# A change to a kernel

A Trainium2 kernel in raw Bass. Each change is traced through the code before it is run; then its result is given, and at the end why.

## The inputs

From the reference program:

~~~python
kernel_name = 'mk_seq_postln_d1_jaxref_r4_5e6651'
_drawn_inputs = setup_inputs
def setup_inputs(seed: int=0):
    np.random.seed(seed)
    _w = jnp.asarray
    def _L0_attn_setup():
        import math
        import jax, jax.numpy as jnp
        import numpy as np
        B, S, DIM, HEADS = (1, 512, 256, 16)
        HEAD_DIM = DIM // HEADS
        key = jax.random.key(seed)
        ks = jax.random.split(key, 6)
        scale = DIM ** (-0.5)
        x = jax.random.normal(ks[0], (B, S, DIM), jnp.float32)
        wq = jax.random.normal(ks[1], (DIM, DIM), jnp.float32) * scale
        wk = jax.random.normal(ks[2], (DIM, DIM), jnp.float32) * scale
        wv = jax.random.normal(ks[3], (DIM, DIM), jnp.float32) * scale
        wo = jax.random.normal(ks[4], (DIM, DIM), jnp.float32) * scale
        pope_bias = -jax.random.uniform(ks[5], (HEADS, HEAD_DIM), jnp.float32) * 3.0
        return {'x': x, 'wq': wq, 'wk': wk, 'wv': wv, 'wo': wo, 'pope_bias': pope_bias}
    _L0_attn_in = _L0_attn_setup()
    def _L0_ffn_setup():
        import math
        import jax, jax.numpy as jnp
        import numpy as np
        D_MODEL = 256
        D_HIDDEN = 1024
        N_EXPERTS = 8
        TOP_K = 2
        CAPACITY_FACTOR = 1.25
        key = jax.random.key(seed)
        ks = jax.random.split(key, 8)
        s = 0.02
        x = jax.random.normal(ks[0], (4, 512, D_MODEL), dtype=jnp.float32)
        router_w = jax.random.normal(ks[1], (D_MODEL, N_EXPERTS), dtype=jnp.float32) * s
        router_b = jnp.zeros((N_EXPERTS,), dtype=jnp.float32)
        w1 = jax.random.normal(ks[2], (N_EXPERTS, D_MODEL, D_HIDDEN), dtype=jnp.float32) * s
        b1 = jnp.zeros((N_EXPERTS, D_HIDDEN), dtype=jnp.float32)
        w2 = jax.random.normal(ks[3], (N_EXPERTS, D_HIDDEN, D_MODEL), dtype=jnp.float32) * s
        b2 = jnp.zeros((N_EXPERTS, D_MODEL), dtype=jnp.float32)
        return {'x': x, 'router_w': router_w, 'router_b': router_b, 'w1': w1, 'b1': b1, 'w2': w2, 'b2': b2}
    _L0_ffn_in = _L0_ffn_setup()
    _d = {'L0_attn_x': _L0_attn_in['x'], 'L0_attn_wq': _L0_attn_in['wq'], 'L0_attn_wk': _L0_attn_in['wk'], 'L0_attn_wv': _L0_attn_in['wv'], 'L0_attn_wo': _L0_attn_in['wo'], 'L0_attn_pope_bias': _L0_attn_in['pope_bias'], 'L0_ffn_router_w': _L0_ffn_in['router_w'], 'L0_ffn_router_b': _L0_ffn_in['router_b'], 'L0_ffn_w1': _L0_ffn_in['w1'], 'L0_ffn_b1': _L0_ffn_in['b1'], 'L0_ffn_w2': _L0_ffn_in['w2'], 'L0_ffn_b2': _L0_ffn_in['b2']}
    _x0 = _d['L0_attn_x']
    _d['L0_attn_x'] = jax.random.normal(jax.random.fold_in(jax.random.key(seed), 1), (4, 1024, 256), dtype=_x0.dtype)
    del _x0
    return _d
def setup_inputs(seed=0):
    import zlib
    import numpy as np
    out = dict(_drawn_inputs(seed))
    spreads = {'L0_ffn_router_b': (0.0, 0.473), 'L0_ffn_b1': (0.0, 0.8), 'L0_ffn_b2': (0.0, 0.4)}
    factors = {}
    for name, (base, spread) in spreads.items():
        noise = np.random.default_rng([zlib.crc32(name.encode()), seed]).standard_normal(out[name].shape)
        drawn = base * np.exp(spread * noise) if base else spread * noise
        out[name] = jnp.asarray(drawn.astype(out[name].dtype))
    for name, factor in factors.items():
        out[name] = (out[name] * factor).astype(out[name].dtype)
    return out
~~~

## The kernel

This version passes the check below. Parts that the changes do not touch are left out, as marked.

~~~python
from contextlib import ExitStack
import concourse.bass as bass
from concourse import mybir
F32 = mybir.dt.float32
F32R = mybir.dt.float32r
BF16 = mybir.dt.bfloat16
I32 = mybir.dt.int32
ALU = mybir.AluOpType
ACT = mybir.ActivationFunctionType
AX = mybir.AxisListType
P = 128
BATCH, SEQ, DIM, HEADS = 4, 1024, 256, 16
HD = DIM // HEADS
EXPERTS, HIDDEN = 8, 1024
TOKENS = BATCH * SEQ
CAP = -(-TOKENS * 5 // (EXPERTS * 4))
SLOTS = EXPERTS * CAP
EPS = 1e-5
PI = 3.1415927410125732
KC = DIM // P
TB = SEQ // P
GH = 4
GROUPS = HEADS // GH
HALF = SEQ // 2
# ... lines 25 to 30 left out
ST = CAP // P
HK = HIDDEN // P
# ... lines 33 to 35 left out
WIDE = TOKEN + 1
# ... lines 37 to 61 left out
    for u, (b, t0, t1) in enumerate(UNITS):
# ... lines 63 to 75 left out
UNITS = [(b, 0, TB) for b in range(BATCH - 1)] + [(BATCH - 1, 0, TB // 2), (BATCH - 1, TB // 2, TB)]
# ... lines 77 to 82 left out
def build(nc, x_d, xT_d, wq_d, wk_d, wv_d, wo_d, bias_d, wr_d, br_d, w1_d, b1_d, w2_d, b2_d,
# ... lines 84 to 87 left out
    number, n = {}, 0
# ... lines 89 to 92 left out
    split_d = nc.dram_tensor("split_scratch", (2, BATCH, 2, HEADS, 2 * HD, SEQ), F32).ap()
    disp_d = nc.dram_tensor("dispatched", (SLOTS, WIDE), F32).ap()
    sum_d = nc.dram_tensor("sum_scratch", (TOKENS + CAP, DIM), F32).ap()
    with ExitStack() as both:
        sb2 = lambda name, shape, dt=F32: both.enter_context(nc.sbuf_tensor(name, shape, dt))
        ident = sb2("ident", [P, P])
        area_k = sb2("area_k", [P, KC * 2 * SEQ])
        area_q = sb2("area_q", [P, 2, 2, SEQ], F32R)
        area_s = sb2("area_s", [P, 2 * 2 * 2 * HALF], F32R)
# ... lines 102 to 108 stand in the diff
    raw1 = area_k[:, 0:KC * HIDDEN].rearrange("p (k n) -> p k n", k=KC)
    raw2 = area_k[:, KC * HIDDEN:].rearrange("p (k n) -> p k n", k=HK)
    w1s = area_s[:].rearrange("p (s k n) -> p s k n", s=2, k=KC)
    w2s = area_q[:].rearrange("p s a n -> p s (a n)").rearrange("p s (k n) -> p s k n", k=HK)
# ... lines 113 to 119 stand in the diff
        area_k, area_q, area_s = areas
        qtrig = sb("qtrig", [P, 2, SEQ])[:]
        ktrig = area_k[:].rearrange("p (k t n) -> p k t n", k=KC, t=2)
        raw1, raw2, w1s, w2s = weight_views(areas)
# ... lines 124 to 158 left out
        onorm = sb("onorm", [P, HALF])
        aTs = [sb(f"aT{i}", [P, KC, SEQ]) for i in range(2)]
# ... lines 161 to 167 stand in the diff
        mask = sb("mask", [P, TB, EXPERTS], BF16)
        before = sb("before", [P, EXPERTS], BF16)
        scatter_idx = sb("scatter_idx", [P, 2, TB], I32)
# ... lines 171 to 176 left out
        s_bias, s_krow = sem("s_bias"), sem("s_krow")
# ... lines 178 to 187 left out
        s_actchain = sem("s_actchain")
        s_angle, s_sin = sem("s_angle"), sem("s_sin")
        s_full, s_free = sem("s_misc_full"), sem("s_misc_free")
# ... lines 191 to 198 left out
        s_ofree, s_norm, s_aT, s_last = sem("s_ofree"), sem("s_onorm"), sem("s_aT"), sem("s_last_tile")
        s_scaled, s_cross = sem("s_scaled"), [sem(f"s_cross{n}") for n in range(2)]
# ... lines 201 to 206 stand in the diff
        block = ctx.enter_context(nc.Block(no_gpsimd_drain=True))
        early = sum(len(jobs.get(s, ())) for s in range(first, 0))
        late = sum(len(jobs.get(s, ())) for s in range(first, NSTEP + 1))
        banks = [misc, *(b[:, n, :] for b in spsum for n in range(2))]
        def bank(job):
            n = number[job]
            if n < early:
                kind, _, i = (*job, 0)[:3]
# ... lines 215 to 239 left out
        rows_ready = [0]
        for u, (_, t0, t1) in enumerate(UNITS):
            rows_ready.append(rows_ready[-1] + ((t1 - t0) // 2 if "pairs" in TAIL[u] else 1))
        def pairs_at(s):
            return [(u, i) for u, (b, t0, t1) in enumerate(UNITS) for i in range((t1 - t0) // 2)
                    if "pairs" in TAIL[u] and s == STEPS * GROUPS * (b + 1) + TAIL[u]["pairs"][i]]
# ... lines 246 to 266 left out
        def store(eng, c, i):
            b, ct, qk, half = c // KC, c % KC, i % 2, i // 2
# ... lines 269 to 282 left out
        def _(sp):
# ... lines 284 to 345 left out
            def gather_heads(blk):
# ... lines 347 to 349 left out
                if b >= 2 and blk % (2 * GROUPS) == 0:
                    sp.wait_ge(s_full, number["tile", b - 2, TB - 1] + 1)
# ... lines 352 to 359 left out
            for grp in range(NG):
# ... lines 361 to 370 left out
                if grp % GROUPS == 0 and b < BATCH - 1:
                    sp.wait_ge(s_full, number["qk", 2 * b + 1, 3] + 1)
                    sp.dma_start(xT, xT_d[b + 1]).then_inc(s_xT, 16)
                if grp % GROUPS == 1 and b:
# ... lines 375 to 377 left out
                    sp.dma_start(ress[b % 2][:, :, 0:DIM], x_d[b]).then_inc(s_res, 16)
                if grp == NG - 1:
                    sp.wait_ge(s_hi, NG * 2)
                    sp.dma_start(raw1, w1_d[0].rearrange("(k p) n -> p k n", p=P)).then_inc(s_w0, 16)
                    sp.dma_start(raw2, w2_d[0].rearrange("(k p) n -> p k n", p=P)).then_inc(s_w0, 16)
                gather_heads(2 * grp)
# ... lines 384 to 390 stand in the diff
            for i in range(2):
# ... lines 392 to 405 left out
            def split_rest(c, i):
# ... lines 407 to 409 left out
                pool.wait_ge(s_full, number["norms", c - 1] + 1)
                pool.tensor_tensor(square[:, i], raw[:], raw[:], ALU.mult).then_inc(s_square, 1)
                pool.wait_ge(s_hi, u + 1)
                pool.tensor_tensor(split[u % 2][:, 1], embs[u % 2][:], split[u % 2][:, 0].bitcast(F32),
                                   ALU.subtract).then_inc(s_split, 1)
                store(pool, c, i)
            def save(u):
                if UNITS[u][0] < BATCH - 1:
                    write_x1(pool, u, s_x1d)
                pool.wait_ge(s_x1, rows_ready[u + 1])
                pool.wait_ge(s_idx, 2 * u + (2 if UNITS[u][0] < BATCH - 1 else 1))
                pool.wait_ge(s_zero, 32)
            def scatter_rows(u, t, k):
                pool.indirect_dma_start(
                    disp_d, bass.IndirectOffsetOnAxis(ap=scatter_idx[:, k, t:t + 1], axis=0),
                    ress[UNITS[u][0] % 2][:, t, :], None, bounds_check=SLOTS - 1,
                    oob_is_err=False).then_inc(s_scat, 16)
            def scatters_at(u, t):
                b, t0, t1 = UNITS[u]
# ... lines 429 to 434 stand in the diff
                        pool.wait_ge(s_idx, 2 * u + 2)
                    for t in tiles:
                        scatter_rows(u, t, k)
            def normalise(blk):
                if blk:
                    pool.wait_ge(s_aT, 16 * GH * blk)
                pool.wait_ge(s_sums, 2 * blk + 2)
                pool.tensor_tensor(onorm[:], oraw[:], oden[:], ALU.mult).then_inc(s_norm, 1)
# ... lines 443 to 445 left out
            for s in range(last + 1):
                for u in splits_at(s):
                    split_rest(u // 4, u % 4)
                if s == 12:
# ... lines 450 to 455 stand in the diff
                        save(u)
                    if b == BATCH - 1 and t == 0:
                        scatter(u, range(t0, t1))
                    for n in scatters_at(u, t):
                        pool.wait_ge(s_score, 2 * s)
# ... lines 461 to 466 stand in the diff
            def chained(ins):
                done[0] += 1
                ins.then_inc(s_actchain, 1)
                act.wait_ge(s_actchain, done[0])
# ... lines 471 to 473 left out
            def softplus(u):
                soft = soft_of(u)
                if u < 4:
                    act.wait_ge(s_full, number["qk", 0, u] + 1)
# ... lines 478 to 481 left out
                act.activation(soft[:], soft[:], ACT.Ln, bias=1.0).then_inc(s_soft, 1)
# ... lines 483 to 485 left out
            def first_values(i):
                act.wait_ge(s_full, number["v", 0, i] + 1)
                act.wait_ge(s_clear, 1)
                src = bank(("v", 0, i))
# ... lines 490 to 492 left out
            def first_batch():
# ... lines 494 to 496 left out
                act.copy(split_of(0)[:, 0], embs[0][:]).then_inc(s_hi, 1)
# ... lines 498 to 503 left out
                act.copy(split_of(2)[:, 0], embs[0][:]).then_inc(s_hi, 1)
# ... lines 505 to 507 left out
                act.copy(split_of(3)[:, 0], embs[1][:]).then_inc(s_hi, 1)
# ... lines 509 to 516 stand in the diff
                    stored(act, NG // 2 - 1, i)
                act.copy(w1s[:, 0], raw1).then_inc(s_whi, 1)
                act.wait_ge(s_score, 2 * (NSTEP - TB))
                act.copy(w2s[:, 0], raw2).then_inc(s_whi, 1)
            def gates_exp(u):
                _, t0, t1 = UNITS[u]
                act.wait_ge(s_logit, u + 1)
                act.activation(rt[:, 0, t0:t1], rt[:, 1, t0:t1], ACT.Exp).then_inc(s_gexp, 1)
            first_batch()
            for s in range(last + 1):
                if s < NSTEP:
                    for u in (2 * s, 2 * s + 1):
# ... lines 529 to 531 left out
                        act.activation(prob[u % NPB][:], spsum[u % NSB][:].rearrange("p a n -> p (a n)"),
                                       ACT.Exp, scale=HD ** -0.5).then_inc(s_exp, 1)
# ... lines 534 to 541 left out
            u = len(UNITS) - 1
            rstd_guess(u)
# ... lines 544 to 552 stand in the diff
                n, kind, i = number[job], job[0], job[-1]
# ... lines 554 to 563 left out
            def x_loaded(b, half):
                if b:
                    pe.wait_ge(s_xT, 16 * b)
                else:
                    pe.wait_ge(s_xfirst[half], 16)
            def run(job):
# ... lines 570 to 572 left out
                if kind == "qk":
                    ct, qk, half = c % KC, i % 2, i // 2
# ... lines 575 to 608 left out
                elif kind == "place":
                    pe.wait_ge(s_mask, c + 1)
                    _, t0, t1 = UNITS[c]
# ... lines 612 to 777 left out
        def _(dve):
            links = [0]
            def link(ins):
                links[0] += 1
                ins.then_inc(s_chain, 1)
                dve.wait_ge(s_chain, links[0])
            counts = {}
            def tell(ins, s):
                counts[s.name] = counts.get(s.name, 0) + 1
                ins.then_inc(s, 1)
                dve.wait_ge(s, counts[s.name])
# ... lines 789 to 810 left out
            def first_product(u):
                qk, half = u % 2, u // 2
# ... lines 813 to 857 left out
            def encode(c, i):
                ct, qk, half = c % KC, i % 2, i // 2
# ... lines 860 to 871 left out
            def read_out(job):
                kind, c, i = (*job, 0)[:3]
                misc = bank(job)
                dve.wait_ge(s_full, number[job] + 1)
# ... lines 876 to 901 left out
                elif kind == "tile":
# ... lines 903 to 906 left out
                    link(dve.tensor_tensor(rt[:, 2, i], misc[:, DIM:TOKEN], xlog[:, b % 2, i], ALU.add))
                    tell(dve.tensor_tensor(res[:, i, 0:DIM], misc[:, 0:DIM], res[:, i, 0:DIM], ALU.add), s_free)
# ... lines 909 to 923 stand in the diff
                tell(dve.tensor_tensor(rt[:, 1, T], rt[:, 0, T], wide(rs[:, 0, T], n), ALU.subtract),
# ... lines 925 to 935 left out
            def last_unit():
                u = len(UNITS) - 1
                b, t0, t1 = UNITS[u]
                T = slice(t0, t1)
                link(dve.tensor_copy(ress[b % 2][:, T, TOKEN], token_no[:, TB * b + t0:TB * b + t1]))
                for t in range(t0, t1):
                    dve.wait_ge(s_last, t - t0 + 1)
# ... lines 943 to 952 stand in the diff
            def norm(u):
                b, t0, t1 = UNITS[u]
# ... lines 955 to 967 stand in the diff
            def top_two(u):
                b, t0, t1 = UNITS[u]
                T, n = slice(t0, t1), t1 - t0
# ... lines 971 to 984 left out
            def slots(u, pos):
                b, t0, t1 = UNITS[u]
                T, n = slice(t0, t1), t1 - t0
# ... lines 988 to 1011 left out
            def sums(part):
                if part == 0:
                    link(dve.stream_shuffle(oden[:], oraw[:], [HD] * 32))
                    return
                half = oden[:, HALF // 2 * (part - 1):HALF // 2 * part]
                tell(dve.reciprocal(half, half), s_sums)
# ... lines 1018 to 1034 left out
            for s in range(last + 1):
# ... lines 1036 to 1057 left out
                    norm(u)
                for u, i in pairs_at(s):
# ... lines 1060 to 1065 stand in the diff
                for part in (slice(0, rows), slice(rows, 2 * rows)):
                    dve.tensor_tensor(parts_w[:, 1, part], raw_w[:, part], parts_w[:, 0, part].bitcast(F32),
                                      ALU.subtract)
def idle_products(pe, bank, square, count):
# ... lines 1070 to 1079 stand in the diff
        sem = lambda name: ctx.enter_context(nc.semaphore(name))
        raw1, raw2, w1s_0, w2s_0 = weight_views(areas)
# ... lines 1082 to 1084 left out
        b2 = sb("b2", [P, EXPERTS, DIM])
        tile_no = sb("tile_no", [P, ST])
        both_rows = sb("rows", [P, 2 * ST * WIDE])
        rows = [both_rows[:, ST * WIDE * i:ST * WIDE * (i + 1)].rearrange("p (t d) -> p t d", t=ST)
# ... lines 1089 to 1117 stand in the diff
        s_b1, s_bias, s_tile = sem("s_b1"), sem("s_bias2"), sem("s_tile")
        s_w1, s_w1hi, s_w1lo = sem("s_w1"), sem("s_w1hi"), sem("s_w1lo")
        s_w2, s_w2hi, s_w2lo = sem("s_w2"), sem("s_w2hi"), sem("s_w2lo")
        s_rows = [sem(f"s_rows{i}") for i in range(2)]
# ... lines 1122 to 1133 stand in the diff
        @block.sync
        def _(sp):
            def load_rows(e):
                if e >= 2:
                    sp.wait_ge(s_index, e - 1)
                sp.dma_start(rows[e % 2], disp_d[e * CAP:(e + 1) * CAP].rearrange("(t p) d -> p t d", p=P)
                             ).then_inc(s_rows[e % 2], 16)
            def load_weights(e):
# ... lines 1142 to 1146 left out
                sp.dma_start(raw2, w2_d[e].rearrange("(k p) n -> p k n", p=P)).then_inc(s_w2, 16)
            for t in range(ST):
                sp.dma_start(rows[0][:, t], disp_d[P * t:P * (t + 1)]).then_inc(s_first[t], 16)
# ... lines 1150 to 1153 left out
            sp.dma_start(b2[:].rearrange("p e d -> p (e d)"), b2_d.to_broadcast((P, EXPERTS * DIM))
                         ).then_inc(s_bias, 16)
# ... lines 1156 to 1190 stand in the diff
                n = ST * e + t
                if e:
# ... lines 1193 to 1200 left out
                ins.then_inc(s_turn, 1)
# ... lines 1202 to 1204 left out
            for e in range(EXPERTS):
                if e:
                    pe.wait_ge(s_w1lo, KC * e)
                for m in range(HK):
                    n = HK * e + m
                    if n >= 2:
                        pe.wait_ge(s_gelu, n - 1)
                    for h in range(2):
                        if m == 0:
                            pe.wait_ge(s_turned, ST * e + -(-CH * (h + 1) // P))
# ... lines 1215 to 1220 left out
                    ins.then_inc(s_h, 1)
                if e:
                    pe.wait_ge(s_w2lo, KC * e)
                for t in range(ST):
                    if e + 1 < EXPERTS:
                        for tt in TURNS[t]:
# ... lines 1227 to 1233 stand in the diff
                        for i, (a, b) in enumerate(TERMS):
                            ins = pe.matmul(yp[n % 2][:, 0:DIM], hids[:, a, m, P * t:P * (t + 1)],
                                            w2s[e % 2][:, b, m, :], start=m == 0 and i == 0,
                                            stop=m == HK - 1 and i == 2)
                    ins.then_inc(s_y, 1)
        @block.scalar
        def _(act):
            def first_half(e):
                act.wait_ge(s_w1, 16 * e)
                if e >= 2:
                    act.wait_ge(s_h, HK * (e - 1))
                act.copy(w1s[e % 2][:, 0], raw1).then_inc(s_w1hi, 1)
            def second_half(e):
                act.wait_ge(s_w2, 16 * e)
# ... lines 1248 to 1253 stand in the diff
                for m in range(HK):
                    n = HK * e + m
                    act.wait_ge(s_h, n + 1)
                    if n >= NH:
# ... lines 1258 to 1293 stand in the diff
            def link(ins):
                links[0] += 1
                ins.then_inc(s_chain, 1)
                dve.wait_ge(s_chain, links[0])
            def turned(e, t):
                n = ST * e + t
                if t == 0 and e >= 2:
                    dve.wait_ge(s_h, HK * (e - 1))
# ... lines 1302 to 1308 stand in the diff
                k = t % KC
                if t < KC:
                    dve.wait_ge(s_w1hi, e)
                    dve.tensor_tensor(w1s[e % 2][:, 1, k], raw1[:, k], w1s[e % 2][:, 0, k].bitcast(F32),
                                      ALU.subtract).then_inc(s_w1lo, 1)
# ... lines 1314 to 1319 left out
            def index(e):
                if e:
                    dve.wait_ge(s_rows[e % 2], 16 * ((e + 1) // 2))
                else:
                    dve.wait_ge(s_tile, 16)
# ... lines 1325 to 1387 stand in the diff
    import concourse.bacc as bacc
# ... lines 1389 to 1434 left out
~~~

## The check

Each version is built for the chip and then run in the instruction-level simulator with its race detector on. The run must end, and the outputs must be finite and agree with the reference within bounds. A version can fail by a data race, a semaphore race, a deadlock, NaN or inf, wrong values, a read of memory that it has not written, or a refusal by the build. The simulator fills memory that was never written with NaN and refuses most reads of bytes that still belong to an earlier tile.

## Change 1, to the kernel above

~~~diff
--- before.py
+++ after.py
@@ -102,7 +102,7 @@
         areas = (area_k, area_q, area_s)
         attention(nc, jobs, soft_at, number, first, last, x_d, xT_d, wq_d, wk_d, wv_d, wo_d, bias_d, wr_d,
                   br_d, trig_d, ident_d, tri_d, blocks_d, rev_d, base_d, blank_d, number_d, wop_d, woz_d, w1_d,
-                  w2_d, split_d, disp_d, sum_d, ident, areas)
+                  w2_d, split_d, disp_d, sum_d, ident, areas, out)
         experts(nc, w1_d, b1_d, w2_d, b2_d, tile_d, disp_d, sum_d, ident, areas, out)
 def weight_views(areas):
     area_k, area_q, area_s = areas
@@ -113,7 +113,7 @@
     return raw1, raw2, w1s, w2s
 def attention(nc, jobs, soft_at, number, first, last, x_d, xT_d, wq_d, wk_d, wv_d, wo_d, bias_d, wr_d, br_d,
               trig_d, ident_d, tri_d, blocks_d, rev_d, base_d, blank_d, number_d, wop_d, woz_d, w1_d, w2_d,
-              split_d, disp_d, sum_d, ident, areas):
+              split_d, disp_d, sum_d, ident, areas, out):
     with ExitStack() as ctx:
         sb = lambda name, shape, dt=F32: ctx.enter_context(nc.sbuf_tensor(name, shape, dt))
         sem = lambda name: ctx.enter_context(nc.semaphore(name))
@@ -161,7 +161,9 @@
         ress = [sb(f"res{i}", [P, TB, WIDE]) for i in range(2)]
         stats = sb("stats", [P, TB, 6])
         mv = sb("mv", [P, TB, 2])
-        lnt = sb("lnt", [P, 5, TB])
+        lnt = sb("lnt", [P, 5, 2, TB])
+        again = sb("again", [P, BATCH, TB])
+        plain = [sb(f"plain{i}", [P, 2, DIM]) for i in range(2)]
         xlog = sb("xlog", [P, 2, TB, EXPERTS])
         rt = sb("rt", [P, 12, TB, EXPERTS])
         rs = sb("rs", [P, 16, TB])
@@ -201,6 +203,9 @@
         s_var, s_rstd, s_x1 = sem("s_var"), sem("s_rstd"), sem("s_x1")
         s_logit, s_gexp, s_mask, s_idx = sem("s_logit"), sem("s_gexp"), sem("s_mask"), sem("s_idx")
         s_scat, s_x1d, s_x1l = sem("s_scat"), sem("s_x1d"), sem("s_x1d_last")
+        s_again, s_plain = sem("s_again"), sem("s_plain")
+        s_scaled_pair, s_base, s_base_last = sem("s_scaled_pair"), sem("s_base"), sem("s_base_last")
+        last_plain = aTs[0].rearrange("p k n -> p (k n)").rearrange("p (t d) -> p t d", t=TB)
         g_full, g_free, g_row = sem("s_gen_full"), sem("s_gen_free"), sem("s_gen_row")
         GEN = 2 * GH * TB
         NCONST = 8
@@ -384,7 +389,10 @@
             for u in range(len(UNITS)):
                 if UNITS[u][0] == BATCH - 1:
                     write_x1(sp, u, s_x1l)
+            sp.wait_ge(s_plain, 1)
+            sp.dma_start(out[BATCH - 1].rearrange("(t p) d -> p t d", p=P), last_plain).then_inc(s_base_last, 16)
             sp.wait_ge(s_x1l, 16 * (len(UNITS) - BATCH + 1))
+            sp.wait_ge(s_base_last, 16)
         @block.gpsimd
         def _(pool):
             pool.memset(row_ones[:].bitcast(F32), 1.0).then_inc(s_krow, 1)
@@ -429,6 +437,19 @@
                 if b == BATCH - 1:
                     return ()
                 return [n for n in range(2 * t0, 2 * t1) if t == 2 + 2 * n]
+            def plain_pair(u, i):
+                b, n = UNITS[u][0], TB // 2 * UNITS[u][0] + i
+                pool.wait_ge(s_x1, rows_ready[u] + i + 1)
+                pool.wait_ge(s_again, b + 1)
+                if n >= 2:
+                    pool.wait_ge(s_base, 16 * (n - 1))
+                for t in range(2):
+                    ins = pool.tensor_scalar(plain[n % 2][:, t, :], ress[b % 2][:, 2 * i + t, 0:DIM],
+                                             again[:, b, 2 * i + t:2 * i + t + 1], None, ALU.mult)
+                ins.then_inc(s_scaled_pair, 1)
+                pool.wait_ge(s_scaled_pair, n + 1)
+                pool.dma_start(out[b, 2 * P * i:2 * P * (i + 1)].rearrange("(t p) d -> p t d", p=P),
+                               plain[n % 2][:]).then_inc(s_base, 16)
             def scatter(u, tiles):
                 for k in range(2):
                     if k:
@@ -450,6 +471,9 @@
                     clear_slots()
                 if (blk := sums_at(s, 2)) is not None:
                     normalise(blk)
+                for u, i in pairs_at(s - 1):
+                    if UNITS[u][0] < BATCH - 1:
+                        plain_pair(u, i)
                 for u, (b, t0, t1) in enumerate(UNITS):
                     t = s - (STEPS * GROUPS * (b + 1) + TAIL[u]["place"])
                     if t == 0:
@@ -461,6 +485,7 @@
                         scatter_rows(u, n // 2, n % 2)
             pool.wait_ge(s_scat, 16 * 2 * TB * BATCH)
             pool.wait_ge(s_x1d, 16 * (BATCH - 1))
+            pool.wait_ge(s_base, 16 * TB // 2 * (BATCH - 1))
         @block.scalar
         def _(act):
             done = [0]
@@ -509,8 +534,8 @@
             def rstd_guess(u):
                 _, t0, t1 = UNITS[u]
                 act.wait_ge(s_var, u + 1)
-                chained(act.activation(lnt[:, 1, t0:t1], lnt[:, 0, t0:t1], ACT.Ln))
-                act.activation(lnt[:, 2, t0:t1], lnt[:, 1, t0:t1], ACT.Exp, scale=-0.5).then_inc(s_rstd, 1)
+                chained(act.activation(lnt[:, 1, :, t0:t1], lnt[:, 0, :, t0:t1], ACT.Ln))
+                act.activation(lnt[:, 2, :, t0:t1], lnt[:, 1, :, t0:t1], ACT.Exp, scale=-0.5).then_inc(s_rstd, 1)
             def weight_halves():
                 act.wait_ge(s_w0, 32)
                 for i in range(4):
@@ -544,9 +569,15 @@
             act.wait_ge(s_scaled, 1)
             for t in range(TB // 2, TB):
                 ins = act.activation(ress[(BATCH - 1) % 2][:, t, 0:DIM], last_bank(t)[:, 0:DIM], ACT.Identity,
-                                     bias=rs[:, 7, t:t + 1], scale=lnt[:, 4, t:t + 1])
+                                     bias=rs[:, 7, t:t + 1], scale=lnt[:, 4, 0, t:t + 1])
             ins.then_inc(s_x1, 1)
             gates_exp(u)
+            act.wait_ge(s_again, BATCH)
+            act.wait_ge(s_x1, rows_ready[-1])
+            act.wait_ge(s_full, number["tile", BATCH - 2, TB - 1] + 1)
+            for t in range(TB):
+                ins = act.mul(last_plain[:, t, :], ress[(BATCH - 1) % 2][:, t, 0:DIM], again[:, BATCH - 1, t:t + 1])
+            ins.then_inc(s_plain, 1)
         @block.tensor
         def _(pe):
             def begin(job):
@@ -909,15 +940,21 @@
                     link(dve.bn_stats(stats[:, i, :], res[:, i, 0:DIM]))
                     link(dve.bn_aggr(mv[:, i, :], stats[:, i, :]))
                     if i + 1 == t1:
-                        tell(dve.tensor_scalar(lnt[:, 0, t0:t1], mv[:, t0:t1, 1], EPS, None, ALU.add), s_var)
+                        tell_variances(slice(t0, t1))
                 elif kind == "place":
                     _, t0, t1 = UNITS[c]
                     slots(c, misc[:, 0:(t1 - t0) * EXPERTS].rearrange("p (t e) -> p t e", e=EXPERTS))
+            def tell_variances(T):
+                link(dve.tensor_scalar(lnt[:, 0, 1, T], mv[:, T, 1], 1 + EPS, EPS * EPS, ALU.mult, ALU.add))
+                tell(dve.tensor_scalar(lnt[:, 0, 0, T], mv[:, T, 1], EPS, None, ALU.add), s_var)
+            def second_scale(b):
+                link(dve.tensor_tensor(again[:, b], lnt[:, 4, 1], lnt[:, 0, 0], ALU.mult))
+                tell(dve.tensor_tensor(again[:, b], again[:, b], lnt[:, 4, 0], ALU.mult), s_again)
             def wide(a, n):
                 return a.unsqueeze(2).to_broadcast((P, n, EXPERTS))
             def logits(t0, t1):
                 T, n = slice(t0, t1), t1 - t0
-                link(dve.tensor_tensor(rt[:, 0, T], rt[:, 2, T], wide(lnt[:, 4, T], n), ALU.mult))
+                link(dve.tensor_tensor(rt[:, 0, T], rt[:, 2, T], wide(lnt[:, 4, 0, T], n), ALU.mult))
                 link(dve.tensor_tensor(rt[:, 0, T], rt[:, 0, T],
                                        br[:].unsqueeze(1).to_broadcast((P, n, EXPERTS)), ALU.add))
                 link(dve.tensor_reduce(rs[:, 0, T], rt[:, 0, T], AX.X, ALU.max))
@@ -943,10 +980,10 @@
                     link(dve.bn_stats(stats[:, t, :], last_bank(t)[:, 0:DIM]))
                     link(dve.bn_aggr(mv[:, t, :], stats[:, t, :]))
                     link(dve.tensor_tensor(rt[:, 2, t], last_bank(t)[:, DIM:TOKEN], xlog[:, b % 2, t], ALU.add))
-                tell(dve.tensor_scalar(lnt[:, 0, T], mv[:, T, 1], EPS, None, ALU.add), s_var)
+                tell_variances(T)
                 dve.wait_ge(s_rstd, u + 1)
-                newton(dve, link, lnt[:, :, T])
-                tell(dve.scalar_tensor_tensor(rs[:, 7, T], mv[:, T, 0], -1.0, lnt[:, 4, T], ALU.mult, ALU.mult),
+                newton(dve, link, lnt[:, :, :, T])
+                tell(dve.scalar_tensor_tensor(rs[:, 7, T], mv[:, T, 0], -1.0, lnt[:, 4, 0, T], ALU.mult, ALU.mult),
                      s_scaled)
                 logits(t0, t1)
                 top_two(u)
@@ -955,13 +992,15 @@
                 link(dve.tensor_copy(ress[b % 2][:, t0:t1, TOKEN],
                                      token_no[:, TB * UNITS[u][0] + t0:TB * UNITS[u][0] + t1]))
                 dve.wait_ge(s_rstd, u + 1)
-                newton(dve, link, lnt[:, :, t0:t1])
+                newton(dve, link, lnt[:, :, :, t0:t1])
                 logits(t0, t1)
+                if b < BATCH - 1:
+                    second_scale(b)
             def norm_pair(u, i):
                 t0, res = UNITS[u][1] + 2 * i, ress[UNITS[u][0] % 2]
                 for t in (t0, t0 + 1):
                     ins = dve.tensor_scalar(res[:, t, 0:DIM], res[:, t, 0:DIM], mv[:, t, 0:1],
-                                            lnt[:, 4, t:t + 1], ALU.subtract, ALU.mult)
+                                            lnt[:, 4, 0, t:t + 1], ALU.subtract, ALU.mult)
                     if t == t0:
                         link(ins)
                 tell(ins, s_x1)
@@ -1060,6 +1099,7 @@
                     norm_pair(u, i)
                 if (u := tail_at(s, "top")) is not None:
                     top_two(u)
+            second_scale(BATCH - 1)
             for n, (raw_w, parts_w) in enumerate(((raw1, w1s), (raw2, w2s))):
                 dve.wait_ge(s_whi, n + 1)
                 rows = raw_w.shape[1] // 2
@@ -1070,10 +1110,10 @@
     for _ in range(count):
         pe.matmul(bank, square[:], square[:], start=True, stop=True)
 def newton(dve, link, lnt):
-    link(dve.tensor_tensor(lnt[:, 3, :], lnt[:, 2, :], lnt[:, 2, :], ALU.mult))
-    link(dve.tensor_tensor(lnt[:, 3, :], lnt[:, 3, :], lnt[:, 0, :], ALU.mult))
-    link(dve.tensor_scalar(lnt[:, 3, :], lnt[:, 3, :], -0.5, 1.5, ALU.mult, ALU.add))
-    link(dve.tensor_tensor(lnt[:, 4, :], lnt[:, 2, :], lnt[:, 3, :], ALU.mult))
+    link(dve.tensor_tensor(lnt[:, 3], lnt[:, 2], lnt[:, 2], ALU.mult))
+    link(dve.tensor_tensor(lnt[:, 3], lnt[:, 3], lnt[:, 0], ALU.mult))
+    link(dve.tensor_scalar(lnt[:, 3], lnt[:, 3], -0.5, 1.5, ALU.mult, ALU.add))
+    link(dve.tensor_tensor(lnt[:, 4], lnt[:, 2], lnt[:, 3], ALU.mult))
 def experts(nc, w1_d, b1_d, w2_d, b2_d, tile_d, disp_d, sum_d, ident, areas, out):
     with ExitStack() as ctx:
         sb = lambda name, shape, dt=F32: ctx.enter_context(nc.sbuf_tensor(name, shape, dt))
@@ -1089,29 +1129,19 @@
                 for i in range(2)]
         gate = [sb(f"gate{i}", [P, ST]) for i in range(2)]
         extra = sb("extra", [P, ST])
-        add_idx = [sb(f"add_idx{i}", [P, ST], I32) for i in range(2)]
+        add_idx = [sb(f"add_idx{i}", [P, ST], I32) for i in range(3)]
         xe = [sb(f"xe{i}", [P, 2, KC, CAP], F32R) for i in range(2)]
         NH = 3
         hraw = [sb(f"hraw{i}", [P, CAP]) for i in range(NH)]
         hid = sb("hid", [P, 2 * HK * CAP], F32R)
         hids = hid[:].rearrange("p (s k n) -> p s k n", s=2, k=HK)
-        biased = [sb(f"biased{i}", [P, DIM]) for i in range(2)]
+        others = sb("others", [P, ST, DIM])
         eo = [sb(f"eo{i}", [P, ST, DIM]) for i in range(2)]
-        area_k = areas[0]
-        half = KC * SEQ
-        y = [area_k[:, half * i:half * (i + 1)].rearrange("p (t d) -> p t d", t=TB) for i in range(2)]
-        y += [b2[:].rearrange("p e d -> p (e d)")[:, 0:TB * DIM].rearrange("p (t d) -> p t d", t=TB),
-              both_rows[:, 0:TB * DIM].rearrange("p (t d) -> p t d", t=TB)]
-        stats = [sb(f"stats2_{i}", [P, TB, 6]) for i in range(2)]
-        mv = sb("mv2", [P, BATCH, TB, 2])
-        lnt = [sb(f"lnt2_{b}", [P, 6, TB]) for b in range(BATCH)]
-        CHUNKS = [(0, 0, TB // 2), (0, TB // 2, TB)]
-        CHUNKS += [(b, 0, TB) for b in range(1, BATCH - 1)]
-        CHUNKS += [(BATCH - 1, 0, TB // 2), (BATCH - 1, TB // 2, TB)]
-        def share(n, eighths):
-            _, t0, t1 = CHUNKS[n]
-            return range(*(t0 + (t1 - t0) * i // 8 for i in eighths))
-        POOL_SHARE, ACT_SHARE = (0, 3), (3, 8)
+        stats = sb("stats2", [P, ST, 6])
+        mv = [sb(f"mv2_{i}", [P, ST, 2]) for i in range(2)]
+        lnt = [sb(f"lnt2_{i}", [P, 6, ST]) for i in range(2)]
+        rows_out = out.rearrange("b s d -> (b s) d")
+        LAST = EXPERTS - 1
         hp = [ctx.enter_context(nc.psum_tensor(f"hp{i}", [P, 2, HALF], F32)) for i in range(2)]
         yp = [ctx.enter_context(nc.psum_tensor(f"yp{i}", [P, HALF], F32)) for i in range(2)]
         tp = [ctx.enter_context(nc.psum_tensor(f"tp{i}", [P, HALF], F32)) for i in range(2)]
@@ -1122,12 +1152,9 @@
         s_first = [sem(f"s_first_rows{t}") for t in range(ST)]
         s_turn, s_xhi, s_turned = sem("s_turn"), sem("s_xhi"), sem("s_turned")
         s_h, s_gelu, s_hhi, s_hid = sem("s_h"), sem("s_gelu"), sem("s_hhi"), sem("s_hid")
-        s_y, s_biased, s_eo, s_add = sem("s_y"), sem("s_biased"), sem("s_eo"), sem("s_add")
-        s_index = sem("s_index")
-        s_donep = sem("s_done_pool")
-        s_load = [sem(f"s_load{n}") for n in range(len(CHUNKS))]
-        s_var, s_rstd = sem("s_var2"), sem("s_rstd2")
-        s_shift, s_donea, s_out = sem("s_shift"), sem("s_done_act"), sem("s_out")
+        s_y, s_z, s_index = sem("s_y"), sem("s_z"), sem("s_index")
+        s_gather, s_sum, s_out = sem("s_gather"), sem("s_sum"), sem("s_out")
+        s_var, s_rstd, s_shift, s_final = sem("s_var2"), sem("s_rstd2"), sem("s_shift"), sem("s_final")
         s_chain, s_actchain = sem("s_chain2"), sem("s_actchain2")
         block = ctx.enter_context(nc.Block())
         TURNS = ((0,), (1,), (2,), (3,), (4,))
@@ -1156,35 +1183,51 @@
             for e in range(2, EXPERTS):
                 load_rows(e)
                 load_weights(e)
-            sp.wait_ge(s_add, 16 * ST * EXPERTS)
-            for n, (b, t0, t1) in enumerate(CHUNKS):
-                sp.dma_start(y[b][:, t0:t1, :],
-                             sum_d[b * SEQ + P * t0:b * SEQ + P * t1].rearrange("(p t) d -> p t d", p=P)
-                             ).then_inc(s_load[n], 16)
-            for n, (b, t0, t1) in enumerate(CHUNKS):
-                sp.wait_ge(s_donea, n + 1)
-                sp.wait_ge(s_donep, n + 1)
-                sp.dma_start(out[b, P * t0:P * t1].rearrange("(p t) d -> p t d", p=P),
-                             y[b][:, t0:t1, :]).then_inc(s_out, 16)
-            sp.wait_ge(s_out, 16 * len(CHUNKS))
         @block.gpsimd
         def _(pool):
+            def gather_sums(e, t):
+                pool.indirect_dma_start(
+                    others[:, t, :], None, sum_d,
+                    bass.IndirectOffsetOnAxis(ap=add_idx[e % 3][:, t:t + 1], axis=0),
+                    bounds_check=TOKENS + CAP - 1).then_inc(s_gather, 16)
+            def store_sums(e, t):
+                pool.wait_ge(s_z, ST * e + t + 1)
+                pool.indirect_dma_start(
+                    sum_d, bass.IndirectOffsetOnAxis(ap=add_idx[e % 3][:, t:t + 1], axis=0),
+                    eo[e % 2][:, t, :], None, bounds_check=TOKENS + CAP - 1).then_inc(s_sum, 16)
+            def store_outputs(e, t):
+                pool.wait_ge(s_final, e + 1 if e < LAST else LAST + t + 1)
+                if t == 0 and e:
+                    pool.wait_ge(s_out, 16 * ST * e)
+                pool.indirect_dma_start(
+                    rows_out, bass.IndirectOffsetOnAxis(ap=add_idx[e % 3][:, t:t + 1], axis=0),
+                    eo[e % 2][:, t, :], None, bounds_check=TOKENS - 1, oob_is_err=False).then_inc(s_out, 16)
             for e in range(EXPERTS):
+                if e:
+                    store_sums(e - 1, ST - 1)
+                if e >= 2:
+                    store_outputs(e - 2, 2)
+                    store_outputs(e - 2, 3)
                 pool.wait_ge(s_index, e + 1)
                 if e:
-                    pool.wait_ge(s_add, 16 * ST * e)
+                    pool.wait_ge(s_sum, 16 * ST * e)
+                    pool.wait_ge(s_z, ST * e)
                 for t in range(ST):
-                    pool.wait_ge(s_eo, ST * e + t + 1)
-                    pool.indirect_dma_start(
-                        sum_d, bass.IndirectOffsetOnAxis(ap=add_idx[e % 2][:, t:t + 1], axis=0),
-                        eo[e % 2][:, t, :], None, bounds_check=TOKENS + CAP - 1,
-                        compute_op=ALU.add).then_inc(s_add, 16)
-            for n, (b, _, _) in enumerate(CHUNKS):
-                pool.wait_ge(s_shift, n + 1)
-                for t in share(n, POOL_SHARE):
-                    ins = pool.tensor_scalar(y[b][:, t, :], y[b][:, t, :], lnt[b][:, 4, t:t + 1],
-                                             lnt[b][:, 5, t:t + 1], ALU.mult, ALU.add)
-                ins.then_inc(s_donep, 1)
+                    pool.wait_ge(s_h, HK * e + 2 + t)
+                    gather_sums(e, t)
+                if e >= 2:
+                    pool.wait_ge(s_h, HK * (e + 1))
+                    store_outputs(e - 2, 4)
+                for t in range(ST - 1):
+                    if e < LAST:
+                        store_sums(e, t)
+                    if e and t >= 2:
+                        store_outputs(e - 1, t - 2)
+            for t in range(2, ST):
+                store_outputs(LAST - 1, t)
+            for t in range(ST):
+                store_outputs(LAST, t)
+            pool.wait_ge(s_out, 16 * ST * EXPERTS)
         @block.tensor
         def _(pe):
             def turn(e, t):
@@ -1227,7 +1270,7 @@
                             turn(e + 1, tt)
                     n = ST * e + t
                     if n >= 2:
-                        pe.wait_ge(s_biased, n - 1)
+                        pe.wait_ge(s_z, n - 1)
                     for m in range(HK):
                         if t == 0:
                             pe.wait_ge(s_hid, HK * e + m + 1)
@@ -1248,6 +1291,26 @@
                 if e >= 2:
                     act.wait_ge(s_y, ST * (e - 1))
                 act.copy(w2s[e % 2][:, 0], raw2).then_inc(s_w2hi, 1)
+            def turned_high(e, t):
+                n = ST * e + t
+                if t == 0 and e >= 2:
+                    act.wait_ge(s_h, HK * (e - 1))
+                act.wait_ge(s_turn, n + 1)
+                act.copy(xe[e % 2][:, 0, :, P * t:P * (t + 1)],
+                         tp[n % 2][:, 0:DIM].rearrange("p (k n) -> p k n", k=KC)).then_inc(s_xhi, 1)
+            def rstd_guess(n, e, T):
+                act.wait_ge(s_var, n + 1)
+                act.activation(lnt[e % 2][:, 1, T], lnt[e % 2][:, 0, T], ACT.Ln).then_inc(s_actchain, 1)
+                act.wait_ge(s_actchain, n + 1)
+                act.activation(lnt[e % 2][:, 2, T], lnt[e % 2][:, 1, T], ACT.Exp, scale=-0.5).then_inc(s_rstd, 1)
+            def normalise(n, e, tiles):
+                act.wait_ge(s_shift, n + 1)
+                for t in tiles:
+                    if e < LAST:
+                        act.wait_ge(s_sum, 16 * (ST * e + t + 1))
+                    ins = act.activation(eo[e % 2][:, t, :], eo[e % 2][:, t, :], ACT.Identity,
+                                         bias=lnt[e % 2][:, 5, t:t + 1], scale=lnt[e % 2][:, 4, t:t + 1])
+                ins.then_inc(s_final, 1)
             act.preload_act_table(ACT.Gelu)
             act.wait_ge(s_b1, 16)
             for e in range(EXPERTS):
@@ -1258,36 +1321,27 @@
                         act.wait_ge(s_hid, n - NH + 1)
                     act.activation(hraw[n % NH][:].rearrange("p (h n) -> p h n", h=2), hp[n % 2][:, :, 0:CH],
                                    ACT.Gelu, bias=b1[:, e, m:m + 1]).then_inc(s_gelu, 1)
+                    if m == 0 and e:
+                        act.wait_ge(s_y, ST * e)
+                    act.wait_ge(s_gelu, n + 1)
+                    act.copy(hids[:, 0, m], hraw[n % NH][:]).then_inc(s_hhi, 1)
                     if e + 1 < EXPERTS and m == 5:
                         first_half(e + 1)
-                if e + 1 < EXPERTS:
-                    second_half(e + 1)
+                if e:
+                    act.preload_act_table_set("natural_log_exp_and_others")
+                    rstd_guess(e - 1, e - 1, slice(0, ST))
                 for t in range(ST):
-                    act.wait_ge(s_biased, ST * e + t + 1)
-                    if t == 0 and e >= 2:
-                        act.wait_ge(s_add, 16 * ST * (e - 1))
-                    act.mul(eo[e % 2][:, t, :], biased[(ST * e + t) % 2][:],
-                            gate[e % 2][:, t:t + 1]).then_inc(s_eo, 1)
-            act.preload_act_table_set("natural_log_exp_and_others")
-            def rstd_guess(n):
-                b, t0, t1 = CHUNKS[n]
-                act.wait_ge(s_var, n + 1)
-                act.activation(lnt[b][:, 1, t0:t1], lnt[b][:, 0, t0:t1], ACT.Ln).then_inc(s_actchain, 1)
-                act.wait_ge(s_actchain, n + 1)
-                act.activation(lnt[b][:, 2, t0:t1], lnt[b][:, 1, t0:t1], ACT.Exp,
-                               scale=-0.5).then_inc(s_rstd, 1)
-            def normalise(n):
-                b = CHUNKS[n][0]
-                act.wait_ge(s_shift, n + 1)
-                for t in share(n, ACT_SHARE):
-                    ins = act.activation(y[b][:, t, :], y[b][:, t, :], ACT.Identity,
-                                         bias=lnt[b][:, 5, t:t + 1], scale=lnt[b][:, 4, t:t + 1])
-                ins.then_inc(s_donea, 1)
-            for n in range(len(CHUNKS) + 1):
-                if n < len(CHUNKS):
-                    rstd_guess(n)
-                if n:
-                    normalise(n - 1)
+                    if e + 1 < EXPERTS:
+                        turned_high(e + 1, t)
+                        if t == 0:
+                            second_half(e + 1)
+                    if e and t == 2:
+                        normalise(e - 1, e - 1, range(ST))
+                if e and e + 1 < EXPERTS:
+                    act.preload_act_table(ACT.Gelu)
+            for t in range(ST):
+                rstd_guess(LAST + t, LAST, slice(t, t + 1))
+                normalise(LAST + t, LAST, (t,))
         @block.vector
         def _(dve):
             links = [0]
@@ -1302,7 +1356,8 @@
                 dve.wait_ge(s_turn, n + 1)
                 src = tp[n % 2][:, 0:DIM].rearrange("p (k n) -> p k n", k=KC)
                 hi, lo = (xe[e % 2][:, i, :, P * t:P * (t + 1)] for i in range(2))
-                dve.tensor_copy(hi, src).then_inc(s_xhi, 1)
+                if e == 0:
+                    dve.tensor_copy(hi, src).then_inc(s_xhi, 1)
                 dve.wait_ge(s_xhi, n + 1)
                 dve.tensor_tensor(lo, src, hi.bitcast(F32), ALU.subtract).then_inc(s_turned, 1)
             def remainder(e, t):
@@ -1325,63 +1380,66 @@
                     for t in range(ST):
                         dve.wait_ge(s_first[t], 16)
                 token = rows[e % 2][:, :, TOKEN]
-                if e >= 2:
-                    dve.wait_ge(s_add, 16 * ST * (e - 1))
+                if e >= 3:
+                    dve.wait_ge(s_out, 16 * ST * (e - 2))
                 link(dve.tensor_copy(gate[e % 2][:], rows[e % 2][:, :, GATES + e]))
                 link(dve.scalar_tensor_tensor(extra[:], token, float(TOKENS), tile_no[:],
                                               ALU.is_ge, ALU.mult))
-                dve.tensor_tensor(add_idx[e % 2][:], extra[:], token, ALU.add).then_inc(s_index, 1)
+                dve.tensor_tensor(add_idx[e % 3][:], extra[:], token, ALU.add).then_inc(s_index, 1)
                 dve.wait_ge(s_index, e + 1)
+            def variance(e, t):
+                link(dve.bn_stats(stats[:, t, :], eo[e % 2][:, t, :]))
+                link(dve.bn_aggr(mv[e % 2][:, t, :], stats[:, t, :]))
+            def tell_variances(n, e, T):
+                dve.tensor_scalar(lnt[e % 2][:, 0, T], mv[e % 2][:, T, 1], EPS, None, ALU.add).then_inc(s_var, 1)
+                dve.wait_ge(s_var, n + 1)
+            def scale_and_shift(n, e, T):
+                dve.wait_ge(s_rstd, n + 1)
+                newton(dve, link, lnt[e % 2][:, :, T])
+                dve.scalar_tensor_tensor(lnt[e % 2][:, 5, T], mv[e % 2][:, T, 0], -1.0, lnt[e % 2][:, 4, T],
+                                         ALU.mult, ALU.mult).then_inc(s_shift, 1)
+            def sums(e, t):
+                n, g = ST * e + t, gate[e % 2][:, t:t + 1]
+                if n == 0:
+                    dve.wait_ge(s_bias, 16)
+                dve.wait_ge(s_gather, 16 * (n + 1))
+                link(dve.scalar_tensor_tensor(others[:, t, :], b2[:, e, :], g, others[:, t, :], ALU.mult, ALU.add))
+                if t == 0 and e >= 2:
+                    dve.wait_ge(s_out, 16 * ST * (e - 1))
+                dve.wait_ge(s_y, n + 1)
+                dve.scalar_tensor_tensor(eo[e % 2][:, t, :], yp[n % 2][:, 0:DIM], g, others[:, t, :],
+                                         ALU.mult, ALU.add).then_inc(s_z, 1)
+                dve.wait_ge(s_z, n + 1)
             for t in range(ST):
                 turned(0, t)
             for e in range(EXPERTS):
                 for m in range(HK):
                     n = HK * e + m
-                    dve.wait_ge(s_gelu, n + 1)
+                    dve.wait_ge(s_hhi, n + 1)
                     if m == 0 and e:
                         dve.wait_ge(s_y, ST * e)
-                    dve.tensor_copy(hids[:, 0, m], hraw[n % NH][:]).then_inc(s_hhi, 1)
-                    dve.wait_ge(s_hhi, n + 1)
                     dve.tensor_tensor(hids[:, 1, m], hraw[n % NH][:], hids[:, 0, m].bitcast(F32),
                                       ALU.subtract).then_inc(s_hid, 1)
                     if m == 1:
                         index(e)
+                    if e and 2 <= m < 2 + ST:
+                        variance(e - 1, m - 2)
+                if e:
+                    tell_variances(e - 1, e - 1, slice(0, ST))
                 for t in range(ST):
                     if e + 1 < EXPERTS:
                         for tt in TURNS[t]:
                             turned(e + 1, tt)
                         remainder(e + 1, t)
-                    n = ST * e + t
-                    dve.wait_ge(s_y, n + 1)
-                    if n == 0:
-                        dve.wait_ge(s_bias, 16)
-                    if n >= 2:
-                        dve.wait_ge(s_eo, n - 1)
-                    dve.tensor_tensor(biased[n % 2][:], yp[n % 2][:, 0:DIM], b2[:, e, :], ALU.add
-                                      ).then_inc(s_biased, 1)
-            def variances(n):
-                b, t0, t1 = CHUNKS[n]
-                dve.wait_ge(s_load[n], 16)
-                for t in range(t0, t1):
-                    ins = dve.bn_stats(stats[n % 2][:, t, :], y[b][:, t, :])
-                link(ins)
-                for t in range(t0, t1):
-                    ins = dve.bn_aggr(mv[:, b, t, :], stats[n % 2][:, t, :])
-                link(ins)
-                dve.tensor_scalar(lnt[b][:, 0, t0:t1], mv[:, b, t0:t1, 1], EPS, None, ALU.add
-                                  ).then_inc(s_var, 1)
-                dve.wait_ge(s_var, n + 1)
-            def scale_and_shift(n):
-                b, t0, t1 = CHUNKS[n]
-                dve.wait_ge(s_rstd, n + 1)
-                newton(dve, link, lnt[b][:, :, t0:t1])
-                dve.scalar_tensor_tensor(lnt[b][:, 5, t0:t1], mv[:, b, t0:t1, 0], -1.0,
-                                         lnt[b][:, 4, t0:t1], ALU.mult, ALU.mult).then_inc(s_shift, 1)
-            for n in range(len(CHUNKS) + 1):
-                if n < len(CHUNKS):
-                    variances(n)
-                if n:
-                    scale_and_shift(n - 1)
+                    sums(e, t)
+                    if e and t == 1:
+                        scale_and_shift(e - 1, e - 1, slice(0, ST))
+                    if e == LAST:
+                        variance(e, t)
+                        tell_variances(LAST + t, e, slice(t, t + 1))
+                        if t:
+                            scale_and_shift(LAST + t - 1, e, slice(t - 1, t))
+            scale_and_shift(LAST + ST - 1, LAST, slice(ST - 1, ST))
 def kernel(L0_attn_x, L0_attn_wq, L0_attn_wk, L0_attn_wv, L0_attn_wo, L0_attn_pope_bias,
            L0_ffn_router_w, L0_ffn_router_b, L0_ffn_w1, L0_ffn_b1, L0_ffn_w2, L0_ffn_b2):
     import numpy as np
~~~

### Trace

1. The hunks in order.
- `attention` receives `out`.
- `lnt` becomes [P,5,2,TB]. `again`, two `plain` buffers, `last_plain` (a view of `aTs[0]`) and six semaphores are added.
- SP stores `last_plain`. Pool gains `plain_pair`, called for `pairs_at(s - 1)`, and a final `s_base` wait.
- ACT takes Ln/Exp over both variance rows and makes the last batch's `last_plain`. DVE gains `tell_variances` and `second_scale`. `newton` loses one index.
- In `experts` the accumulating scatter and the final load/normalise phase go. Each expert now gathers `sum_d` rows into `others`, adds, scatters to `sum_d` (all but the last), normalises `eo` in place and scatters to `out`. `add_idx` has three buffers.
- ACT takes over the high halves of `hids` and, from expert 1, of `xe`.

2. Arithmetic of a dropped token. With v the first variance, the normalised row has variance v/(v+EPS). The needed scale is 1/sqrt(v/(v+EPS)+EPS) = sqrt(v+EPS)/sqrt(v(1+EPS)+EPS²). The code stores v(1+EPS)+EPS² in row 1 and v+EPS in row 0. `second_scale` forms `lnt[4,1]*lnt[0,0]*lnt[4,0]`, which is exactly that. The normalised row has mean zero, so no shift is needed.

3. Does each kept token end with the right output? Expert e writes LN(x1 + contributions up to e) to `out`, and a token's later expert overwrites it. `store_outputs(e, 0)` waits for `s_out` at 16*5*e, so all earlier writes have landed. A blank slot has a token of at least TOKENS, so `bounds_check=TOKENS - 1, oob_is_err=False` drops it. Gate times (y + b2) is split into two products with the same sum.

4. Counts in attention. `plain_pair` has n = 4b+i for b = 0..2, hence 12 DMAs, and the end waits for 16*4*3 = 192. For u=0, i=0 it needs `s_x1` 1 and `s_again` 1. `norm` calls `second_scale(0)` before the pairs. The entries of TAIL are left out; with pairs for units 0 to 2 the count matches. The offsets `2*P*i` and "(t p)" match tile t at token 128t+p.

5. Is `ress` reloaded under `plain_pair`? SP's waits at 375 to 377 are left out. Pool waits for `s_scaled_pair` before going on, so any scatter issued later on Pool follows that read. A reload that waits for those scatters is ordered, but the wait itself is not visible.

6. `last_plain` covers `aTs[0]`, used by batches 0 and 2. ACT waits for tile (2, 7) in `s_full`, the last PE read, before writing. It also waits for all `s_x1` and for `s_again` 4. DVE issues `second_scale(3)` after its loop and before the `s_whi` waits. The last Exp comes before ACT's wait, so no cycle arises. `aTs[0].rearrange` is called on a handle where other lines write `[:]`; a tensor-level `rearrange` exists, so this is only a slight risk.

7. Expert pipeline, e=0. DVE makes the `xe` high halves and increments `s_xhi` five times. ACT's first increment is at n=5, after `turn(1,0)`, which PE issues after hidden matmuls that needed `s_turned` 5. The two producers of `s_xhi` are therefore ordered. Gathers wait for `s_h` 2..6. `sums(0,t)` waits for gather and y, then increments `s_z`. `store_sums(0,0..3)` follows, and tile 4 at the start of e=1.

8. Middle trip, e=3. Pool stores sums (2,4), outputs (1,2),(1,3), waits for `s_index` 4, `s_sum` 240 and `s_z` 15, then gathers. `index(3)` waits for `s_out` 80, expert 0's outputs, whose last tile was issued in Pool's trip 2. `sums(3,0)` waits for 160, experts 0 and 1; (1,4) is issued once `s_h` is 32, before `store_sums(3,0)`. ACT's `normalise(2)` at t=2 needs `s_shift` 3, given after `sums(3,1)`. Outputs (2,0) come after `store_sums(3,2)`, so nothing waits backwards.

9. Last trip, e=7. Expert 7's sums are not stored and `s_z` still reaches 40. `normalise(6)` brings `s_final` to 7, and the last tiles bring 8..12, matching `LAST + t + 1`. `s_var`, `s_rstd` and `s_shift` also run to 12. DVE at t=1 gives shift 7 before waiting for `s_rstd` 8, so ACT can leave its loop. Outputs total 40 DMAs, 640.

10. Buffer reuse. `eo[e % 2]` is rewritten after outputs of e-2 (`s_out`) and sums of e-2. `add_idx[e % 3]` is rewritten after outputs of e-3. `others` is rewritten after `s_z` 5e. `hids[:,0,0]` waits for `s_y`, and `hraw` waits for `s_hid`. `normalise` reaches its `s_sum` waits after `s_shift`, which depends on gathers of the next expert, issued after all of those sums. `lnt` and `mv` alternate behind `s_rstd`.

11. Can different increments meet the `s_gather` wait? Five Pool gathers share it, and DVE waits for 16*(n+1) without Pool waiting for each one. `s_base` at 16*(n-1) is alike: DMA n-1 may be in flight. The Trainium skill's DMA page says that DMAs sharing one semaphore in flight can pass such a wait early, as the engines finish independently. This is a real hazard on the chip. Whether the check models single-queue Pool completions that finely is not shown. It stays open.

12. Overlap in `sum_d`: `store_sums(e,0)` may run beside `gather_sums(e,4)`. Tokens within one expert are distinct, and blank rows get distinct `tile_no` offsets, so no row is shared. The contents of the blank tail come from omitted lines.

13. Legality and space. `sums` has one PSUM tensor input, `yp`. Pool touches only SBUF. The indirect DMAs and their index forms suit Pool. Attention grows by about 4.4 KB per partition and `experts` by a few KB; the attention total cannot be formed.

14. Weighing. Counts, reuse and values close. The riskiest new access is the in-place normalisation of `eo` while its sum store may still read it, closed by `act.wait_ge(s_sum, 16 * (ST * e + t + 1))` together with the ordering of step 10. The remaining danger is a semaphore race on `s_base` first, then on `s_gather`. The forecast leans to a pass, with that race as the main alternative.

Verdict before the run: it passes the check (chance of passing: 60 in 100).

### Result

The version failed with a semaphore race.

~~~text
SemaphoreRace: Pool (I-928) waits for semaphore $176 s_base >= 16, which can be met by Pool (I-915) (incremented it to 16) and also by Pool (I-921) (incremented it to 32): on hardware the wait may pass after either.
~~~

## Trying a fix

Step 11 found this fault: the wait for 16 is n=2, I-915 and I-921 are n=0 and n=1. A semaphore per `plain` buffer cures it. `s_gather` needs one per tile; the per-tile `s_sum` waits in `normalise` become one counting the whole expert.

~~~diff
--- before.py
+++ after.py
@@ -205,5 +205,6 @@
         s_scat, s_x1d, s_x1l = sem("s_scat"), sem("s_x1d"), sem("s_x1d_last")
         s_again, s_plain = sem("s_again"), sem("s_plain")
-        s_scaled_pair, s_base, s_base_last = sem("s_scaled_pair"), sem("s_base"), sem("s_base_last")
+        s_scaled_pair, s_base_last = sem("s_scaled_pair"), sem("s_base_last")
+        s_base = [sem(f"s_base{i}") for i in range(2)]
         last_plain = aTs[0].rearrange("p k n -> p (k n)").rearrange("p (t d) -> p t d", t=TB)
         g_full, g_free, g_row = sem("s_gen_full"), sem("s_gen_free"), sem("s_gen_row")
@@ -443,5 +444,5 @@
                 pool.wait_ge(s_again, b + 1)
                 if n >= 2:
-                    pool.wait_ge(s_base, 16 * (n - 1))
+                    pool.wait_ge(s_base[n % 2], 16 * (n // 2))
                 for t in range(2):
                     ins = pool.tensor_scalar(plain[n % 2][:, t, :], ress[b % 2][:, 2 * i + t, 0:DIM],
@@ -450,5 +451,5 @@
                 pool.wait_ge(s_scaled_pair, n + 1)
                 pool.dma_start(out[b, 2 * P * i:2 * P * (i + 1)].rearrange("(t p) d -> p t d", p=P),
-                               plain[n % 2][:]).then_inc(s_base, 16)
+                               plain[n % 2][:]).then_inc(s_base[n % 2], 16)
             def scatter(u, tiles):
                 for k in range(2):
@@ -486,5 +487,6 @@
             pool.wait_ge(s_scat, 16 * 2 * TB * BATCH)
             pool.wait_ge(s_x1d, 16 * (BATCH - 1))
-            pool.wait_ge(s_base, 16 * TB // 2 * (BATCH - 1))
+            for i in range(2):
+                pool.wait_ge(s_base[i], 16 * TB // 4 * (BATCH - 1))
         @block.scalar
         def _(act):
@@ -1154,5 +1156,6 @@
         s_h, s_gelu, s_hhi, s_hid = sem("s_h"), sem("s_gelu"), sem("s_hhi"), sem("s_hid")
         s_y, s_z, s_index = sem("s_y"), sem("s_z"), sem("s_index")
-        s_gather, s_sum, s_out = sem("s_gather"), sem("s_sum"), sem("s_out")
+        s_gather = [sem(f"s_gather{t}") for t in range(ST)]
+        s_sum, s_out = sem("s_sum"), sem("s_out")
         s_var, s_rstd, s_shift, s_final = sem("s_var2"), sem("s_rstd2"), sem("s_shift"), sem("s_final")
         s_chain, s_actchain = sem("s_chain2"), sem("s_actchain2")
@@ -1190,5 +1193,5 @@
                     others[:, t, :], None, sum_d,
                     bass.IndirectOffsetOnAxis(ap=add_idx[e % 3][:, t:t + 1], axis=0),
-                    bounds_check=TOKENS + CAP - 1).then_inc(s_gather, 16)
+                    bounds_check=TOKENS + CAP - 1).then_inc(s_gather[t], 16)
             def store_sums(e, t):
                 pool.wait_ge(s_z, ST * e + t + 1)
@@ -1306,7 +1309,7 @@
             def normalise(n, e, tiles):
                 act.wait_ge(s_shift, n + 1)
+                if e < LAST:
+                    act.wait_ge(s_sum, 16 * ST * (e + 1))
                 for t in tiles:
-                    if e < LAST:
-                        act.wait_ge(s_sum, 16 * (ST * e + t + 1))
                     ins = act.activation(eo[e % 2][:, t, :], eo[e % 2][:, t, :], ACT.Identity,
                                          bias=lnt[e % 2][:, 5, t:t + 1], scale=lnt[e % 2][:, 4, t:t + 1])
@@ -1403,5 +1406,5 @@
                 if n == 0:
                     dve.wait_ge(s_bias, 16)
-                dve.wait_ge(s_gather, 16 * (n + 1))
+                dve.wait_ge(s_gather[t], 16 * (e + 1))
                 link(dve.scalar_tensor_tensor(others[:, t, :], b2[:, e, :], g, others[:, t, :], ALU.mult, ALU.add))
                 if t == 0 and e >= 2:
~~~

Each `s_base` semaphore now has one DMA in flight and ends at 96. Each gather semaphore rises once per expert, its next increment held behind `s_z`. The `s_sum` wait counts all stores through expert e; later ones follow Pool's wait for that count. Five more semaphores are needed across the two functions. The main risk is a second fault in `experts`, or in left-out lines that reload `ress`. Chance of passing: 73 in 100.

The patched version passed the check.

The run confirms that the patched version passes; it was not run on a chip. The patch cures the fault: each intermediate `s_base` wait now means the store two pairs back, and both `plain` buffers still alternate. The `s_gather` and `s_sum` hunks were not tested alone, so their need is not proven; the `s_sum` wait asks for a count that `s_shift` already implies.

## Why change 1 failed

For a wait on a count, an uncounted increment is safe when it is ordered after the wait or after the increments that the wait counted. Store n-1 is issued before the wait, with nothing placing its increments behind those of store n-2. The message shows this rule, and the Trainium skill's DMA page gives its ground: a DMA's 16 increments come from engines that finish independently. On a chip `tensor_scalar` could then overwrite `plain[0]` while store 0 still reads it, which is real harm. Before the change `plain_pair` did not exist, and the final loads each had their own `s_load[n]`.

The trace in hindsight. Step 11 found the pair and the skill's rule, then left it open because "Whether the check models single-queue Pool completions that finely is not shown". The check lists a semaphore race among its failures, and the message shows that it applies this to two Pool DMAs. Step 4 had counted only the total of 192, which is sound at the end but not for the intermediate waits. Step 14 named this race as the main danger, yet leaned to a pass over a hazard that step 11 had called real. Its "Counts, reuse and values close" does not hold for the intermediate `s_base` waits. Step 1 miscounts without effect on the result: it says six semaphores, and the diff adds five to `attention`.

The `s_gather` suspicion has the same form: five gathers per expert share it, and `16 * (n + 1)` is a partial count for every tile but the last. No run shows the check reaching it. The patched version removes it with `s_gather[t]` and `16 * (e + 1)`.

Step 14 also credited, beside the ordering of step 10, `act.wait_ge(s_sum, 16 * (ST * e + t + 1))`, which for every tile but the last is another partial count and on its own identifies no particular store. The real protection is the one step 10 gave: `s_shift` follows gathers issued after the full `s_sum` count. The patched version waits for `16 * ST * (e + 1)`.

To carry over. When several DMAs share one semaphore, list at each intermediate wait the DMAs that may have been issued on it by then. If their increments total more than the awaited value, and the extra ones are ordered neither after the wait nor after the increments that it counts, the wait does not prove that the counted DMAs finished, even on a single queue.
